# A change to a kernel

A Trainium2 kernel in raw Bass. Each change is traced through the code before it is run; then its result is given, and at the end why.

## The inputs

The reference program's inputs, by name, type and shape:

~~~text
x: float32 [6250, 64]
src: int32 [200000]
dst: int32 [200000]
edge_attr_64: float32 [200000, 64]
L0_gnn_Wl1: float32 [64, 64]
L0_gnn_bl1: float32 [64]
L0_gnn_Wr1: float32 [64, 64]
L0_gnn_br1: float32 [64]
L0_gnn_We1: float32 [64, 64]
L0_gnn_att1: float32 [64]
L0_gnn_bo1: float32 [64]
L0_gnn_Wl2: float32 [64, 64]
L0_gnn_bl2: float32 [64]
L0_gnn_Wr2: float32 [64, 64]
L0_gnn_br2: float32 [64]
L0_gnn_We2: float32 [64, 64]
L0_gnn_att2: float32 [64]
L0_gnn_bo2: float32 [64]
L0_gnn_Wskip: float32 [64, 64]
L0_gnn_bskip: float32 [64]
L1_gnn_eps: float32 []
L1_gnn_W1: float32 [64, 64]
L1_gnn_b1: float32 [64]
L1_gnn_W2: float32 [64, 64]
L1_gnn_b2: float32 [64]
L1_gnn_gamma: float32 [64]
L1_gnn_beta: float32 [64]
L2_gnn_qk_w: float32 [64, 64]
L2_gnn_qk_b: float32 [64]
L2_gnn_v_w: float32 [64, 64]
L2_gnn_v_b: float32 [64]
L2_gnn_o_w: float32 [64, 64]
L2_gnn_o_b: float32 [64]
L2_gnn_ln_g: float32 [64]
L2_gnn_ln_b: float32 [64]
L3_gnn_W1: float32 [64, 128]
L3_gnn_b1: float32 [128]
L3_gnn_W2: float32 [128, 64]
L3_gnn_b2: float32 [64]
~~~

## The kernel

This version passes the check below. Parts that the changes do not touch are left out, as marked.

~~~python
import concourse.bass as bass
from concourse import mybir
from contextlib import ExitStack
import numpy as np
F32 = mybir.dt.float32
BF16 = mybir.dt.bfloat16
I32 = mybir.dt.int32
I16 = mybir.dt.int16
ALU = mybir.AluOpType
ACT = mybir.ActivationFunctionType
AX = mybir.AxisListType
P = 128
# ... lines 13 to 23 left out
TG = 4
# ... lines 25 to 27 left out
HB = 2 * NT
HALF = P // 2
# ... lines 30 to 43 left out
NWC = -(-NW // P)
# ... lines 45 to 58 left out
    def sb(self, name, shape, dt=F32, ctx=None):
        return (ctx or self.ctx).enter_context(self.nc.sbuf_tensor(name, shape, dt))
    def ps(self, name, shape, dt=F32, ctx=None):
        return (ctx or self.ctx).enter_context(self.nc.psum_tensor(name, shape, dt))
    def sem(self, name):
        self.sems.append(self.held.enter_context(self.nc.semaphore(name)))
        return self.sems[-1]
def clear_gone(pool, k):
    for sem in k.gone_sems:
# ... lines 68 to 84 left out
def fill(pe, k, bank, products):
    for _ in range(products):
        pe.matmul(bank[:, 0:P], k.ones[:], k.ident[:], start=True, stop=True)
# ... lines 88 to 91 left out
def layer_norm(nc, k, tag, src, dst, tmp, st, relu_in=False, relu_out=False, add_to=None, filled=0):
# ... lines 93 to 96 left out
    with ExitStack() as own:
# ... lines 98 to 103 left out
        def _(dve):
            for j, (a, z) in enumerate(PARTS):
# ... lines 106 to 113 left out
            for j, (a, z) in enumerate(PARTS):
# ... lines 115 to 130 left out
        def _(act):
# ... lines 132 to 134 left out
            for j, (a, z) in enumerate(PARTS):
# ... lines 136 to 147 left out
def linear(nc, k, tag, h, w_d, width, out, ident, ring=None, rows_d=None, src_d=None, code_d=None):
# ... lines 149 to 151 left out
    last = len(groups) - 1
    with ExitStack() as own:
# ... lines 154 to 198 left out
        def _(act):
            for g, (a, z) in enumerate(groups):
# ... lines 201 to 206 left out
        def _(dve):
# ... lines 208 to 210 left out
            for g, (a, z) in enumerate(groups):
                dve.wait_ge(s_made, g + 1)
                dve.tensor_copy(out[:, a:z, 0:width], made[g % 2][:, 0:z - a, 0:width]).then_inc(s_out, 1)
class Counting:
    def __init__(self, k, ctx):
        sb = lambda n, s, d=F32: k.sb("adj_" + n, s, d, ctx)
        self.low = sb("low", [P, NCH + SPARE])
# ... lines 218 to 224 left out
        self.tiles = sb("tiles", [P, 2, NT, WT, WD], BF16)
class Ring:
    def __init__(self, k, tag, ctx):
        self.rows = k.sb(tag + "_rows", [P, RING, GC, D + 1], F32, ctx)
        self.idx = k.sb(tag + "_idx", [P, RING, GC], I32, ctx)
        sem = lambda n: k.ctx.enter_context(k.nc.semaphore(f"{tag}_{n}"))
# ... lines 231 to 235 left out
def store_rows(sp, ring, rows_d, xlr, s_evacuated):
    for a, z in PIECES:
        sp.wait_ge(s_evacuated, z)
        at = slice(a * TG, min(z * TG, NT))
        sp.dma_start(rows_d.rearrange("(t p) f -> p t f", p=P)[:, at, :], xlr[:, at, 0:D]).then_inc(ring.s_stored, 16)
# ... lines 241 to 255 left out
def store_right(eng, xr_d, xr3, empty_row, s_xr_out, parts, s_part=None):
    for n, (a, z) in enumerate(parts):
# ... lines 258 to 266 left out
def prologue(nc, k, ins, x, h, square, stats, vec, eps_sb, identb, iota_node, turns_sb, dst16_d, code_d, scr_d, mm_d, plan, xlr,
             ring, rows_d, xr_d):
    ident, ones = k.ident, k.ones
# ... lines 270 to 288 left out
    low, key, winbase, iota_lo, iota_key, wtab = (plan.low, plan.key, plan.winbase, plan.iota_lo, plan.iota_key,
# ... lines 290 to 293 left out
    with ExitStack() as own:
        sb = lambda n, sh, d=F32: k.sb("pro_" + n, sh, d, own)
# ... lines 296 to 329 left out
        first = sb("first", [P, NWC])
        last = sb("last", [P, NWC])
# ... lines 332 to 377 left out
        def _(act):
# ... lines 379 to 384 left out
            for j, (a, z) in enumerate(PARTS):
# ... lines 386 to 406 left out
            for level in range(3):
                for j, (a, z) in enumerate(PARTS):
# ... lines 409 to 418 left out
        def _(pe):
# ... lines 420 to 450 left out
            for j, what in enumerate((first, last)):
# ... lines 452 to 456 left out
        def _(pool):
# ... lines 458 to 480 left out
            def left_over(level):
                for j, (a, z) in enumerate(PARTS):
# ... lines 483 to 523 left out
        def edge_keys(dve):
# ... lines 525 to 529 left out
            dve.tensor_copy(low[:, 0:NCH], cond[:].bitcast(I32))
# ... lines 531 to 535 left out
        def normalize(dve):
# ... lines 537 to 543 left out
            for j, (a, z) in enumerate(PARTS):
# ... lines 545 to 599 left out
        def window_search(dve, a):
# ... lines 601 to 604 left out
            dve.tensor_tensor_reduce(junk[:], cond[:], down[:], 1.0, 0.0, ALU.mult, ALU.max, accum_out=first[:, a:a + 1])
# ... lines 606 to 608 left out
        def window_table(dve):
            dve.tensor_scalar(first[:], first[:], -1.0, BIG, ALU.mult, ALU.add)
# ... lines 611 to 614 left out
            dve.tensor_tensor(first[:], first[:], junk[:, 0:NWC], ALU.min)
            dve.drain()
            dve.tensor_tensor(last[:], last[:], first[:], ALU.subtract)
# ... lines 618 to 634 left out
        def _(dve):
# ... lines 636 to 639 left out
            dve.memset(ones[:], 1.0)
# ... lines 641 to 646 left out
            dve.memset(low[:, NCH:], 0.0)
# ... lines 648 to 659 left out
def gat_edges(nc, k, tag, ea_d, src_d, dst16_d, code_d, rows_d, xr_d, we_d, att_d, acc, top, ident,
              iota_node, turns_sb, plan, adj_d, second, xlr, rest, ring):
    names = ("masked", "message", "fifth", "relu", "score", "top", "weight", "turned", "evac", "sum", "acc",
             "topped", "olded")
    s = {n: k.sem(f"{tag}_{n}") for n in names}
    delay = {"masked": 0, "message": 0, "fifth": 0, "relu": 1, "score": 1, "top": 2, "weight": 2, "turned": 2, "evac": 2,
             "sum": 3, "acc": 4, "topped": 3, "olded": 2}
# ... lines 667 to 669 left out
    s_hot = [k.sem(f"{tag}_hot_{x}") for x in ("first", "even", "odd")]
    s_used = [k.sem(f"{tag}_used_{x}") for x in ("first", "even", "odd")]
# ... lines 672 to 684 left out
    with ExitStack() as own:
        sb = lambda n, sh, d=F32: k.sb(f"{tag}_{n}", sh, d, own)
# ... lines 687 to 712 left out
        def _(sp):
# ... lines 714 to 726 left out
            def group_parts(u, first=False):
                g = group_of(sp, pair, group, u)
                if not first:
# ... lines 730 to 732 left out
            def range_parts(u):
# ... lines 734 to 739 left out
                blocks = [sp.snap(half[0], min_val=0, max_val=HB), sp.snap(half[1], min_val=1, max_val=HB - 1)]
                for j in range(2):
                    sp.dma_start(xr[HALF * j:HALF * (j + 1), u, :],
                                 xr_d[bass.ds(blocks[j], 1), :, :]).then_inc(s_ld[u], 16)
# ... lines 744 to 776 left out
        def _(pool):
# ... lines 778 to 780 left out
            def gather(summed, u, filled):
                pool.wait_ge(s_id[u], filled * 32 + 16)
                pool.sem_inc(s_loaded, 1)
                pool.wait_ge(s["sum"], summed)
# ... lines 785 to 792 left out
            with pool.Fori(1, WOVEN) as i:
                for u in range(RING):
                    gather(count("sum", i * RING + u, RING), u, i)
            for u in range(ODD):
                gather(count("sum", WOVEN * RING + u, RING), u, WOVEN)
            freed, gone = pool.alloc_register(tag + "_pool_freed"), pool.alloc_register(tag + "_pool_gone")
            pool.reg_mov(freed, count("sum", TAIL, RING))
# ... lines 800 to 806 left out
        def _(dve):
            dve.sem_inc(s["sum"], FREE + 3)
# ... lines 809 to 850 left out
            def hot(slot, w):
                c = dve.snap(here, min_val=0, max_val=NCH + SPARE - 1)
                dve.tensor_scalar(plan.hot_lo[:, slot, :], plan.iota_lo[:], plan.low[:, bass.ds(c, 1)], None, ALU.is_equal)
# ... lines 854 to 866 left out
            def turn(i, woven):
                tiles = [dve.snap(r, min_val=0, max_val=IDLE) for r in carry]
                for u in range(TURN):
# ... lines 870 to 886 left out
                    dve.wait_ge(s["sum"], count("sum", step, 4))
# ... lines 888 to 909 left out
            def drained(u):
# ... lines 911 to 924 left out
                dve.wait_ge(s["sum"], count("sum", step, 4))
# ... lines 926 to 943 left out
        def _(act):
            for n in ("fifth", "weight", "evac"):
                act.sem_inc(s[n], FREE)
            if second:
                for level in range(3):
                    for j, (a, z) in enumerate(PARTS):
# ... lines 950 to 965 left out
            def visit(step, u, drained=False):
# ... lines 967 to 981 left out
                act.wait_ge(s["sum"], count("sum", step, 4))
# ... lines 983 to 1034 left out
        def _(pe):
# ... lines 1036 to 1061 left out
            def turn(i, woven, first=False):
                visits(i * RING, RING, i, woven, first)
            def visits(first_step, many, filled, woven, first=False, back=None, slot=0):
                for u in range(many):
# ... lines 1066 to 1090 left out
                    if not (first and u < 3):
# ... lines 1092 to 1097 left out
                        last.then_inc(s["sum"], 1)
# ... lines 1099 to 1117 left out
            for u in range(DRAIN):
# ... lines 1119 to 1134 left out
                if u < 3:
# ... lines 1136 to 1141 left out
                    last.then_inc(s["sum"], 1)
                count_edges(TAIL + u, counts[u % 2])
@phase
def gat_merge(nc, k, tag, acc, top, filled=0):
    s_diff, s_exp = k.sem(tag + "_merge_diff"), k.sem(tag + "_merge_exp")
    k.sems.append(k.adjacency_stored[0])
    with ExitStack() as own:
# ... lines 1149 to 1154 left out
        low, high, every = slice(0, HALF), slice(HALF, P), slice(0, P)
# ... lines 1156 to 1164 left out
        def _(dve):
            dve.memset(odd[:], CEIL)
            dve.drain()
            dve.tensor_copy(odd[low, 1:NT], tops[low, 0:NT - 1, 1])
# ... lines 1169 to 1175 left out
            dve.wait_ge(s_exp, 1)
            dve.tensor_tensor(wide[:, :, 0, :], wide[:, :, 0, :], scale(every, 0, 0), ALU.mult)
            dve.tensor_tensor(wide[low, 0:NT - 1, 1, :], wide[low, 0:NT - 1, 1, :], scale(low, 1, 1), ALU.mult)
            dve.tensor_tensor(wide[high, :, 1, :], wide[high, :, 1, :], scale(high, 1, 0), ALU.mult)
            dve.drain()
            dve.tensor_tensor(wide[low, 1:NT, 0, :], wide[low, 1:NT, 0, :], wide[low, 0:NT - 1, 1, :], ALU.add)
            dve.tensor_tensor(wide[high, :, 0, :], wide[high, :, 0, :], wide[high, :, 1, :], ALU.add)
        @block.scalar
        def _(act):
            act.wait_ge(s_diff, 1)
            act.activation(fall[:], fall[:], ACT.Exp).then_inc(s_exp, 1)
        if filled:
            @block.tensor
            def _(pe):
                pe.wait_ge(s_exp, 1)
                fill(pe, k, bank, filled)
def gat_mean(nc, k, acc, out, bias_sb, st, add=None):
# ... lines 1193 to 1207 left out
def propagate(nc, k, tag, adj_d, src, parts, out, deg, scale=None, eps_sb=None, bias=None, out_d=None):
# ... lines 1209 to 1213 left out
    W = 3 * D + 1
# ... lines 1215 to 1217 left out
    with ExitStack() as own:
# ... lines 1219 to 1264 left out
        def _(act):
            act.sem_inc(s_st, 2)
            for level in range(3):
                for j, (a, z) in enumerate(PARTS):
# ... lines 1269 to 1284 left out
        def _(dve):
# ... lines 1286 to 1290 left out
            for level in range(2):
                for j, (a, z) in enumerate(PARTS):
# ... lines 1293 to 1329 left out
def mlp(nc, k, tag, h, wa_d, hid, wb_d, bias_row, out, ident):
# ... lines 1331 to 1334 left out
    last = len(groups) - 1
    with ExitStack() as own:
# ... lines 1337 to 1352 left out
        def _(pe):
# ... lines 1354 to 1360 left out
            def first(g):
# ... lines 1362 to 1380 left out
            for g in range(1, last + 3):
                if g <= last:
                    turn(g)
                if 1 <= g <= last + 1:
                    first(g - 1)
# ... lines 1386 to 1388 left out
        def _(act):
            for g, (a, z) in enumerate(groups):
# ... lines 1391 to 1396 left out
        def _(dve):
# ... lines 1398 to 1406 left out
            for g, (a, z) in enumerate(groups):
# ... lines 1408 to 1417 left out
def batch_norm(nc, k, z, h, x, ones, gb_d):
# ... lines 1419 to 1422 left out
    with ExitStack() as own:
        sb = lambda n, s: k.sb("bn_" + n, s, F32, own)
# ... lines 1425 to 1476 left out
        def _(pe):
            for j in range(2):
                pe.wait_ge(s_sq, j + 1)
                pe.matmul(tot[:, 64 * j:64 * j + D], ones[:], sums[:, j, :], start=True, stop=True).then_inc(s_mm, 1)
            pe.wait_ge(s_row, 1)
            pe.matmul(bp[:, 0:2 * D], ones[0:1, :], row[:].rearrange("o a f -> o (a f)"), start=True, stop=True).then_inc(s_bp, 1)
# ... lines 1483 to 1487 left out
        def _(act):
            for j, (a, b) in enumerate(PARTS):
# ... lines 1490 to 1493 left out
@phase
def keys_and_values(nc, k, h, w_d, keys, values, ident):
    s_w, s_one, s_turned, s_ht, s_keys, s_vals, s_kout, s_vout = (
        k.sem("kv_" + x) for x in ("w", "one", "turned", "ht", "keys", "values", "keys_out", "values_out"))
    groups = tile_groups()
    last = len(groups) - 1
    with ExitStack() as own:
        wk = k.sb("kv_wk", [D + 1, 2, D], F32, own)
        wv = k.sb("kv_wv", [D + 1, D], F32, own)
        ht = k.sb("kv_ht", [D + 1, 2, TG * P], F32, own)
        turned = [k.ps(f"kv_tp{j}", [P, TG * P], F32, own) for j in range(2)]
        kp = [k.ps(f"kv_kp{j}", [P, TG * P], F32, own) for j in range(2)]
        vp = [k.ps(f"kv_vp{j}", [P, 512], F32, own) for j in range(2)]
        block = own.enter_context(nc.Block())
        @block.gpsimd
        def _(pool):
            clear_gone(pool, k)
        @block.sync
        def _(sp):
            for j in range(2):
                sp.dma_start(wk[:, j, :], w_d[:, 0:D]).then_inc(s_w, 16)
            sp.dma_start(wv[:], w_d[:, D:2 * D]).then_inc(s_w, 16)
        @block.tensor
        def _(pe):
            def turn(g):
                a, z = groups[g]
                if g >= 2:
                    pe.wait_ge(s_ht, g - 1)
                for t in range(a, z):
                    op = pe.transpose(turned[g % 2][0:D, (t - a) * P:(t - a + 1) * P], h[:, t, :], ident[:])
                op.then_inc(s_turned, 1)
            def apply(g):
                a, z = groups[g]
                n = (z - a) * P
                pe.wait_ge(s_ht, g + 1)
                if g >= 2:
                    pe.wait_ge(s_kout, g - 1)
                    pe.wait_ge(s_vout, g - 1)
                    pe.nop(nofuse=True)
                pe.matmul(kp[g % 2][:, 0:n], wk[:].rearrange("p a f -> p (a f)"), ht[:, g % 2, 0:n],
                          start=True, stop=True).then_inc(s_keys, 1)
                for t in range(a, z):
                    op = pe.matmul(vp[g % 2][:, (t - a) * D:(t - a + 1) * D], ht[:, g % 2, (t - a) * P:(t - a + 1) * P],
                                   wv[:], start=True, stop=True)
                op.then_inc(s_vals, 1)
            turn(0)
            fill(pe, k, kp[1], 10)
            pe.wait_ge(s_w, 48)
            pe.wait_ge(s_one, 1)
            for g in range(1, last + 1):
                turn(g)
                apply(g - 1)
            apply(last)
        @block.scalar
        def _(act):
            for g, (a, z) in enumerate(groups):
                act.wait_ge(s_turned, g + 1)
                if g >= 2:
                    act.wait_ge(s_vals, g - 1)
                n = (z - a) * P
                act.activation(ht[0:D, g % 2, 0:n], turned[g % 2][0:D, 0:n], ACT.Copy).then_inc(s_ht, 1)
        @block.vector
        def _(dve):
            dve.memset(ht[D:D + 1, :, :], 1.0).then_inc(s_one, 1)
            for g, (a, z) in enumerate(groups):
                n = (z - a) * P
                dve.wait_ge(s_keys, g + 1)
                dve.tensor_copy(keys[:, a:z, :].rearrange("p t n -> p (t n)"), kp[g % 2][:, 0:n]).then_inc(s_kout, 1)
                dve.wait_ge(s_vals, g + 1)
                dve.tensor_copy(values[:, a:z, :].rearrange("p t f -> p (t f)"), vp[g % 2][:, 0:(z - a) * D]
                                ).then_inc(s_vout, 1)
@phase
def attention(nc, k, adj_d, keys, values, out, ident, ones):
    GT = 4
    GROUPS = NT // GT
    LAST = NT - GROUPS * GT
    W = GT * P
    U = 2 * W
    END = NT - 1
    UNITS = END // 2
# ... lines 1574 to 1586 stand in the diff
        fold = k.sb("at_fold", [P, D], F32, own)
        pick = k.sb("at_pick", [P, 1], F32, own)
        five = k.sb("at_five", [P, 1], F32, own)
        minus = k.sb("at_minus", [P, 1], F32, own)
        ask = k.sb("at_ask", [P, 2, GT, P], F32, own)
        adj = k.sb("at_adj", [P, GT, NT * P], BF16, own)
        ex = k.sb("at_ex", [P, ES, GT, 2, P], F32, own)
# ... lines 1594 to 1600 stand in the diff
        sps = [k.ps(f"at_s{j}", [P, U], F32, own) for j in range(2)]
        vps = [k.ps(f"at_v{j}", [P, W], F32, own) for j in range(2)]
        dps = k.ps("at_d", [P, W], F32, own)
        fps = k.ps("at_f", [P, W], F32, own)
        block = own.enter_context(nc.Block())
        @block.gpsimd
        def _(pool):
            clear_gone(pool, k)
        folded = fps[:, 0:GT * (D + 1)].rearrange("p (a f) -> p a f", f=D + 1)
        def units_in(tiles):
            return UNITS if tiles == GT else FEW
        def end_score(tiles):
            return fps[:, W - tiles * P:W]
        def blocks(u, tiles):
            if tiles == GT:
                return [(2 * u + h, h, slice(0, GT)) for h in range(2)]
            return [(2 * GT * u + 2 * q + h, h, slice(q, q + 1)) for q in range(GT) for h in range(2)]
        def turned_unit(bank):
            return bank[:].rearrange("p (h a d) -> p a h d", h=2, d=P)
# ... lines 1620 to 1636 stand in the diff
        def _(sp):
            def group(g, tiles):
                for p in range(NPC):
                    sp.wait_ge(s_weight, units_of(g, (4 * p + 3 if p < NPC - 1 else UNITS) - (UNITS + 1)))
                    at = slice(p * PIECE * P, ((p + 1) * PIECE if p < NPC - 1 else NT) * P)
                    sp.dma_start(adj[:, 0:tiles, at], adj_d[bass.ds(g * GT, tiles), :, at].rearrange("a p f -> p a f")
                                 ).then_inc(s_in[p], 16)
            def ask_next(g, slot, tiles=GT):
                sp.wait_ge(s_score, units_of(g - 2, UNITS))
                sp.nop(nofuse=True)
                sp.dma_start(ask[:, slot, 0:tiles, :], keys[:, bass.ds(g * GT, tiles), :]).then_inc(s_ask[slot], 16)
            for slot in range(2):
                sp.dma_start(ask[:, slot, :, :], keys[:, slot * GT:slot * GT + GT, :]).then_inc(s_ask[slot], 16)
            group(0, GT)
            with sp.Fori(0, GROUPS // 2 - 1) as i:
                ask_next(i * 2 + 2, 0)
                group(i * 2 + 1, GT)
                ask_next(i * 2 + 3, 1)
                group(i * 2 + 2, GT)
            ask_next(GROUPS, 0, LAST)
            group(GROUPS - 1, GT)
            group(GROUPS, LAST)
        @block.tensor
        def _(pe):
            pe.sem_inc(s_score, AHEAD)
            pe.sem_inc(s_value, AHEAD)
            pe.sem_inc(s_ones, AHEAD)
            pe.wait_ge(s_set, 1)
            def score(g, u, tiles, odd):
                if u == UNITS:
                    if tiles == GT:
                        pe.wait_ge(s_out, g + 1)
                    pe.matmul(end_score(tiles), keys[0:D, END, :], ask[0:D, odd, 0:tiles, :].rearrange("p a n -> p (a n)"),
                              start=True, stop=True).then_inc(s_score, 1)
                    return
                if u < 2:
# ... lines 1673 to 1679 stand in the diff
                    pe.wait_ge(s_low, lows_of(g, u - 2))
                for c, h, at in blocks(u, tiles):
                    rows = slice(h * D, h * D + D)
                    last = pe.matmul(sps[u % 2][:, h * W + at.start * P:h * W + at.stop * P], keys[rows, c, :], ask[rows, odd, 0:tiles, :].rearrange("p a n -> p (a n)"),
                                     start=True, stop=True)
                last.then_inc(s_score, 1)
            def value(g, u, tiles, odd):
                w = tiles * P
                if u == 0:
                    pe.wait_ge(s_evac, g + 1)
                pe.wait_ge(s_weight, units_of(g, units_in(tiles) if u == UNITS else u))
                if u == UNITS:
                    for h in range(2):
                        at = slice(h * w // 2, (h + 1) * w // 2)
                        last = pe.matmul(vps[odd][h * D:h * D + D, at], values[:, END, :], wt_end[:, at], start=False, stop=True)
                else:
                    for c, h, at in blocks(u, tiles):
                        last = pe.matmul(vps[odd][h * D:h * D + D, 0:w], values[:, c, :], wt[:, u % WS, at, h, :],
                                         start=(c < 2), stop=False)
                last.then_inc(s_value, 1)
            def total(g, jj, tiles):
# ... lines 1701 to 1716 stand in the diff
                for h in range(4):
                    at = slice(h * w // 4, (h + 1) * w // 4)
                    last = pe.matmul(dps[32 * h:32 * h + 32, at], ones[:, 0:32], wt_end[:, at], start=False, stop=True)
                last.then_inc(s_ones, 1)
# ... lines 1721 to 1727 stand in the diff
                    last = pe.matmul(folded[:, a, D:D + 1], dens[:, at], pick[:], start=True, stop=True)
                last.then_inc(s_fold, 1)
            def close(g, odd):
                for u in range(UNITS + 1 - LAG, UNITS + 1):
                    value(g, u, GT, odd)
            def group(g, turn, tiles, odd, first=False):
                pe.wait_ge(s_ask[odd], turn * 16 + 16)
                n = units_in(tiles)
                for u in range(n):
# ... lines 1737 to 1750 stand in the diff
                score(g, UNITS, tiles, odd)
                if tiles == GT:
                    value(g, UNITS - LAG, tiles, odd)
            group(0, 0, GT, 0, True)
            with pe.Fori(0, GROUPS // 2 - 1) as i:
                group(i * 2 + 1, i, GT, 1)
                group(i * 2 + 2, i + 1, GT, 0)
            group(GROUPS - 1, GROUPS // 2 - 1, GT, 1)
# ... lines 1759 to 1766 stand in the diff
            fill(pe, k, sps[0], 12)
        @block.scalar
        def _(act):
            act.sem_inc(s_exp, AHEAD)
            act.sem_inc(s_low, AHEAD)
            act.sem_inc(s_evac, 2)
            act.wait_ge(s_set, 1)
            def evacuate(g, tiles, odd):
# ... lines 1775 to 1781 stand in the diff
                act.activation(dens[:, 0:w], dps[:, 0:w], ACT.Copy).then_inc(s_evac, 1)
            def direct(g, u):
                act.wait_ge(s_score, units_of(g, u))
                act.wait_ge(s_weight, back(g, u, ES))
                act.activation(ex[:, u % ES, :, :, :], turned_unit(sps[u % 2]), ACT.Exp, scale=1.0 / 8.0).then_inc(s_exp, 1)
            def direct_end(g, tiles):
                act.wait_ge(s_score, units_of(g, units_in(tiles)))
                act.wait_ge(s_weight, units_of(g - 1, UNITS))
                act.activation(ex_end[:, 0:tiles * P], end_score(tiles), ACT.Exp, scale=1.0 / 8.0).then_inc(s_exp, 1)
            def low(g, u):
                act.wait_ge(s_score, units_of(g, u))
                act.wait_ge(s_weight, back(g, u, ES))
                act.activation(ex[:, u % ES, :, :, :], turned_unit(sps[u % 2]), ACT.Relu, bias=five[:], scale=1.0 / 8.0).then_inc(s_low, 1)
            def late(g, u):
# ... lines 1796 to 1810 stand in the diff
            with act.Fori(0, GROUPS // 2 - 1) as i:
# ... lines 1812 to 1830 stand in the diff
            dve.tensor_tensor(fold[:], ident[:, 0:D], ident[:, D:P], ALU.add)
            dve.tensor_reduce(pick[:], ident[:].rearrange("p (a b) -> p a b", b=32)[:, :, 0], AX.X, ALU.add)
            dve.memset(five[:], 5.0)
            dve.memset(minus[:], -5.0)
            dve.drain().then_inc(s_set, 1)
            dve.sem_inc(s_weight, AHEAD)
            dve.sem_inc(s_out, 1)
            dve.sem_inc(s_fold, 1)
            def clip(g, u):
                e = flat(ex[:, u % ES])
                dve.wait_ge(s_exp, directs_of(g, u))
# ... lines 1842 to 1848 stand in the diff
                    return adj[:, :, 2 * u * P:2 * (u + 1) * P]
                return adj[:, 0, 2 * GT * u * P:2 * GT * (u + 1) * P].rearrange("p (q d) -> p q d", q=GT)
            def weigh(g, u, tiles):
                piece = u // 4 if tiles == GT else u
                view = lambda s: s.rearrange("p a h d -> p a (h d)")
# ... lines 1854 to 1859 stand in the diff
                else:
                    dve.wait_ge(s_late, lows_of(g, u) - AHEAD)
                    dve.scalar_tensor_tensor(w, e, HIGH, a, ALU.min, ALU.mult).then_inc(s_weight, 1)
            def weigh_end(g, tiles):
# ... lines 1864 to 1878 stand in the diff
                dve.drain()
                dve.reciprocal(den[:, 1, 0:tiles], den[:, 0, 0:tiles])
                dve.drain()
# ... lines 1882 to 1917 stand in the diff
        @block.vector
        def _(dve):
            if scale is not None:
                dve.tensor_tensor(y[:], y[:], scale[:].unsqueeze(1).to_broadcast([P, NT, D]), ALU.mult)
                dve.drain()
                dve.tensor_tensor(y[:], y[:], shift[:].unsqueeze(1).to_broadcast([P, NT, D]), ALU.add)
                dve.drain()
            dve.tensor_tensor(x[:], x[:], y[:], ALU.add)
@phase
def degree_scale(nc, k, deg, dinv):
    s_d, s_r = k.sem("deg_plus"), k.sem("deg_root")
    with nc.Block() as block:
        @block.gpsimd
        def _(pool):
            clear_gone(pool, k)
        @block.vector
        def _(dve):
            dve.tensor_scalar(deg[:, 0:NT], deg[:, 0:NT], 1.0, None, ALU.add).then_inc(s_d, 1)
            dve.wait_ge(s_r, 1)
            dve.reciprocal(dinv[:, 0:NT], dinv[:, 0:NT])
        @block.scalar
        def _(act):
            act.wait_ge(s_d, 1)
            act.activation(dinv[:, 0:NT], deg[:, 0:NT], ACT.Sqrt).then_inc(s_r, 1)
STAGE = "full"
def build(nc, ins, out_d, stage):
    ctx = ExitStack()
    with ctx:
        k = Kit(nc, ctx)
        dram = lambda n, s, d: nc.dram_tensor(n, s, d).ap()
        rows_d = dram("rows_scr", (NP, ROW), F32)
        xr_d = dram("xr_scr", (HB + 1, HALF, XR), BF16)
        dst16_d = dram("dst16_scr", (EP,), I16)
        code_d = dram("code_scr", (VTAB,), I16)
        scr_d = dram("table_scr", (2 * NGP,), F32)
        mm_d = dram("chunk_scr", (2 * NCC * P,), F32)
        adj_d = dram("adj_scr", (NT, P, NT * P), BF16)
        node = lambda n, c, w=D, d=F32: k.sb(n, [P, NT, w], d, c)
        x = node("x_sb", ctx)
        h = node("h_sb", ctx)
        ident = k.sb("ident", [P, P])
        ones = k.sb("ones", [P, P])
        identb = k.sb("identb", [P, P], BF16)
        iota_node = k.sb("iota_node", [P, HB])
        turns = k.sb("turns", [P, 1], I32)
        stats = k.sb("stats", [P, 4, NT + 1])
        vec = {n: k.sb("v_" + n, [P, D]) for n in ("bo1", "bo2", "ln_g", "ln_b", "gcn_b2")}
        eps_sb = k.sb("v_eps", [P, 1])
        k.ones, k.ident = ones, ident
        def norm(tag, src, dst, **kw):
            with ExitStack() as own:
                layer_norm(nc, k, tag, src, dst, node(tag + "_tmp", own), stats, **kw)
        with ExitStack() as lay:
            plan = Counting(k, lay)
            g = node("g_sb", lay)
            for n in (1, 2):
                tag = f"gat{n}"
                with ExitStack() as edges:
                    acc = k.sb(tag + "_acc", [P, HB, D + 1], F32, edges)
                    xlr = acc[:].rearrange("p b f -> p (b f)")[:, 0:NT * 2 * D].rearrange("p (t f) -> p t f", f=2 * D)
                    ring = Ring(k, tag, edges)
                    if n == 1:
                        prologue(nc, k, ins, x, h, g, stats, vec, eps_sb, identb, iota_node, turns, dst16_d, code_d, scr_d, mm_d,
                                 plan, xlr, ring, rows_d, xr_d)
                    else:
                        linear(nc, k, tag + "_lin", g, ins["wlr2"], 2 * D, xlr, ident, ring, rows_d, ins["src_g"], code_d)
                    top = k.sb(tag + "_top", [P, HB], F32, edges)
                    gat_edges(nc, k, tag, ins["ea"], ins["src_g"], dst16_d.rearrange("(g e) -> g e", e=GE), code_d,
                              rows_d, xr_d, ins[f"we{n}"], ins[f"att{n}"], acc, top, ident, iota_node, turns, plan, adj_d, n - 1,
                              xlr, g, ring)
                    gat_merge(nc, k, tag, acc, top, 66 * (n - 1))
                    if n == 1:
                        gat_mean(nc, k, acc, g, vec["bo1"], stats)
                    else:
                        with ExitStack() as own:
                            skip = node("skip", own)
                            linear(nc, k, "skip", h, ins["wskip"], D, skip, ident)
                            gat_mean(nc, k, acc, g, vec["bo2"], stats, skip)
                if n == 1:
                    if stage == "gat1":
# ... lines 1998 to 2013 left out
        batch_norm(nc, k, z, h, x, ones, ins["gin_gb"])
# ... lines 2015 to 2018 left out
        with ExitStack() as own:
# ... lines 2020 to 2022 left out
            attention(nc, k, adj_d, keys, values, z, ident, ones)
# ... lines 2024 to 2104 left out
~~~

## The check

Each version is built for the chip and then run in the instruction-level simulator with its race detector on. The run must end, and the outputs must be finite and agree with the reference within bounds. A version can fail by a data race, a semaphore race, a deadlock, NaN or inf, wrong values, a read of memory that it has not written, or a refusal by the build. The simulator fills memory that was never written with NaN and refuses most reads of bytes that still belong to an earlier tile.

## Change 1, to the kernel above

~~~diff
--- before.py
+++ after.py
@@ -1574,13 +1574,13 @@
     FEW = END // (2 * GT)
     PIECE = 8
     NPC = END // PIECE
-    ES, WS, TS = 4, 6, 4
+    ES, WS = 4, 6
     LAG = 4
     AHEAD = 64
     LOW, HIGH = float(np.exp(-5.0)), float(np.exp(5.0))
     s_set, s_ask = k.sem("at_set"), [k.sem(f"at_ask{j}") for j in range(2)]
     s_in = [k.sem(f"at_in{j}") for j in range(NPC)]
-    s_low, s_late, s_sum, s_ones = (k.sem("at_" + n) for n in ("low", "late", "sum", "ones"))
+    s_low, s_late, s_ones = (k.sem("at_" + n) for n in ("low", "late", "ones"))
     s_score, s_exp, s_clip, s_weight, s_value, s_evac, s_fold, s_out = (
         k.sem("at_" + n) for n in ("score", "exp", "clipped", "weight", "value", "evac", "folded", "out"))
     with ExitStack() as own:
@@ -1594,7 +1594,6 @@
         ex_end = k.sb("at_ex_end", [P, W], F32, own)
         wt = k.sb("at_wt", [P, WS, GT, 2, P], F32, own)
         wt_end = k.sb("at_wt_end", [P, W], F32, own)
-        two = k.sb("at_two", [P, TS, GT, 2, P], F32, own)
         sums = k.sb("at_sums", [P, W], F32, own)
         dens = k.sb("at_dens", [P, W], F32, own)
         den = k.sb("at_den", [P, 2, GT], F32, own)
@@ -1620,17 +1619,15 @@
         def flat(unit):
             return unit.rearrange("p a h d -> p (a h d)")
         def is_direct(u):
-            return u % 4 == 3
+            return u % 2 == 1
         def units_of(g, u):
             return g * (UNITS + 1) + (u + 1 + AHEAD)
         def lows_of(g, u):
-            return g * (UNITS // 4 * 3) + ((u // 4 * 3 + u % 4) + 1 + AHEAD)
+            return g * (UNITS // 2) + (u // 2 + 1 + AHEAD)
         def directs_of(g, u):
-            return g * (UNITS // 4 + 1) + (u // 4 + 1 + AHEAD)
-        def sums_of(g, j):
-            return g * (UNITS // 2) + (j + 1)
+            return g * (UNITS // 2 + 1) + (u // 2 + 1 + AHEAD)
         def ones_of(g, jj):
-            return g * (UNITS // 4 + 1) + (jj + 1 + AHEAD)
+            return g * (UNITS // 2 + 1) + (jj + 1 + AHEAD)
         def back(g, u, slots):
             return units_of(g, u - slots) if u >= slots else units_of(g, u + UNITS - slots - (UNITS + 1))
         @block.sync
@@ -1673,7 +1670,7 @@
                     if u == 0:
                         pe.wait_ge(s_low, lows_of(g, UNITS - 2 - UNITS))
                     else:
-                        pe.wait_ge(s_exp, directs_of(g, UNITS - 1) - (UNITS // 4 + 1))
+                        pe.wait_ge(s_exp, directs_of(g, UNITS - 1) - (UNITS // 2 + 1))
                 elif is_direct(u - 2):
                     pe.wait_ge(s_exp, directs_of(g, u - 2))
                 else:
@@ -1701,16 +1698,10 @@
                 w = tiles * P
                 if jj == 0:
                     pe.wait_ge(s_evac, g + 2)
-                if tiles == GT:
-                    pe.wait_ge(s_sum, sums_of(g, 2 * jj + 1))
-                    for i in range(4):
-                        last = pe.matmul(dps[32 * i:32 * i + 32, 0:w], ones[:, 0:32],
-                                         two[:, (2 * jj + i // 2) % TS, :, i % 2, :], start=(jj == 0), stop=False)
-                else:
-                    pe.wait_ge(s_sum, sums_of(g, jj))
-                    for i in range(2 * GT):
-                        last = pe.matmul(dps[32 * (i % 4):32 * (i % 4) + 32, 0:w], ones[:, 0:32],
-                                         two[:, jj % TS, i // 2, i % 2, :], start=(jj == 0 and i < 4), stop=False)
+                for n, (c, h, at) in enumerate(blocks(2 * jj, tiles) + blocks(2 * jj + 1, tiles)):
+                    u = 2 * jj + (n >= len(blocks(0, tiles)))
+                    last = pe.matmul(dps[32 * (n % 4):32 * (n % 4) + 32, 0:w], ones[:, 0:32], wt[:, u % WS, at, h, :],
+                                     start=(jj == 0 and n < 4), stop=False)
                 last.then_inc(s_ones, 1)
             def total_end(tiles):
                 w = tiles * P
@@ -1721,7 +1712,7 @@
             def turn_back(g, tiles):
                 pe.wait_ge(s_evac, g + 3)
                 pe.wait_ge(s_out, g + 1)
-                pe.wait_ge(s_exp, directs_of(g, UNITS if tiles == GT else 4 * (FEW // 4)))
+                pe.wait_ge(s_exp, directs_of(g, UNITS if tiles == GT else FEW))
                 for a in range(tiles):
                     at = slice(a * P, a * P + P)
                     pe.matmul(folded[:, a, 0:D], sums[:, at], fold[:], start=True, stop=True)
@@ -1737,14 +1728,13 @@
                     score(g, u, tiles, odd)
                     if u >= LAG:
                         value(g, u - LAG, tiles, odd)
-                        if tiles == GT and (u - LAG) % 4 == 1 and u - LAG >= 5:
-                            total(g, (u - LAG) // 4 - 1, tiles)
+                        if (u - LAG) % 2 == 1:
+                            total(g, (u - LAG) // 2, tiles)
                     elif not first:
                         value(g - 1, u + UNITS + 1 - LAG, GT, 1 - odd)
-                        if u == 0:
-                            total(g - 1, UNITS // 4 - 2, GT)
+                        if u == LAG - 2:
+                            total(g - 1, UNITS // 2 - 1, GT)
                         if u == LAG - 1:
-                            total(g - 1, UNITS // 4 - 1, GT)
                             total_end(GT)
                     if u == (9 if tiles == GT else n - 1) and not first:
                         turn_back(g - 1, GT)
@@ -1759,8 +1749,8 @@
             group(GROUPS, GROUPS // 2, LAST, 0)
             for u in range(FEW - LAG, FEW):
                 value(GROUPS, u, LAST, 0)
-            for jj in range(FEW // 2):
-                total(GROUPS, jj, LAST)
+                if u % 2 == 1:
+                    total(GROUPS, u // 2, LAST)
             value(GROUPS, UNITS, LAST, 0)
             total_end(LAST)
             turn_back(GROUPS, LAST)
@@ -1775,7 +1765,7 @@
                 w = tiles * P
                 last = UNITS if tiles == GT else FEW
                 act.wait_ge(s_value, units_of(g, last))
-                act.wait_ge(s_ones, ones_of(g, UNITS // 4 if tiles == GT else FEW // 2))
+                act.wait_ge(s_ones, ones_of(g, (UNITS if tiles == GT else FEW) // 2))
                 act.wait_ge(s_fold, g + 1)
                 act.nop(nofuse=True)
                 act.activation(sums[:, 0:w], vps[odd][:, 0:w], ACT.Copy)
@@ -1796,15 +1786,11 @@
                 act.wait_ge(s_low, lows_of(g, u))
                 act.activation(flat(ex[:, u % ES]), flat(ex[:, u % ES]), ACT.Exp, bias=minus[:]).then_inc(s_late, 1)
             def group(g, odd, first=False):
-                for u in range(0, UNITS, 4):
+                for u in range(0, UNITS, 2):
                     low(g, u)
-                    low(g, u + 1)
+                    direct(g, u + 1)
                     late(g, u)
-                    low(g, u + 2)
-                    late(g, u + 1)
-                    direct(g, u + 3)
-                    late(g, u + 2)
-                    if u == 4 and not first:
+                    if u == 2 and not first:
                         evacuate(g - 1, GT, 1 - odd)
                 direct_end(g, GT)
             group(0, 0, True)
@@ -1812,19 +1798,13 @@
                 group(i * 2 + 1, 1)
                 group(i * 2 + 2, 0)
             group(GROUPS - 1, 1)
-            low(GROUPS, 0)
-            low(GROUPS, 1)
-            late(GROUPS, 0)
-            low(GROUPS, 2)
-            late(GROUPS, 1)
-            direct(GROUPS, 3)
-            late(GROUPS, 2)
-            low(GROUPS, 4)
-            evacuate(GROUPS - 1, GT, 1)
-            low(GROUPS, 5)
-            late(GROUPS, 4)
+            for u in range(0, FEW, 2):
+                low(GROUPS, u)
+                direct(GROUPS, u + 1)
+                late(GROUPS, u)
+                if u == 2:
+                    evacuate(GROUPS - 1, GT, 1)
             direct_end(GROUPS, LAST)
-            late(GROUPS, 5)
             evacuate(GROUPS, LAST, 0)
         @block.vector
         def _(dve):
@@ -1842,7 +1822,7 @@
                 dve.tensor_scalar(e, e, HIGH, LOW, ALU.min, ALU.max).then_inc(s_clip, 1)
             def clip_end(g, tiles):
                 e = ex_end[:, 0:tiles * P]
-                dve.wait_ge(s_exp, directs_of(g, UNITS if tiles == GT else 4 * (FEW // 4)))
+                dve.wait_ge(s_exp, directs_of(g, UNITS if tiles == GT else FEW))
                 dve.tensor_scalar(e, e, HIGH, LOW, ALU.min, ALU.max).then_inc(s_clip, 1)
             def near(u, tiles):
                 if tiles == GT:
@@ -1854,6 +1834,7 @@
                 w, e, a = view(wt[:, u % WS]), view(ex[:, u % ES]), near(u, tiles)
                 dve.wait_ge(s_in[piece], g * 16 + 16)
                 dve.wait_ge(s_value, back(g, u, WS))
+                dve.wait_ge(s_ones, ones_of(g, (u - WS) // 2) if u >= WS else ones_of(g - 1, (u + UNITS - WS) // 2))
                 if is_direct(u):
                     dve.wait_ge(s_clip, directs_of(g, u) - AHEAD)
                     dve.tensor_tensor(w, e, a, ALU.mult).then_inc(s_weight, 1)
@@ -1864,15 +1845,10 @@
                 view = lambda s: s[:, 0:tiles * P].rearrange("p (a d) -> p a d", d=P)
                 dve.wait_ge(s_in[NPC - 1], g * 16 + 16)
                 dve.wait_ge(s_value, units_of(g - 1, UNITS))
-                dve.wait_ge(s_ones, ones_of(g - 1, UNITS // 4))
-                dve.wait_ge(s_clip, directs_of(g, UNITS if tiles == GT else 4 * (FEW // 4)) - AHEAD)
+                dve.wait_ge(s_ones, ones_of(g - 1, UNITS // 2))
+                dve.wait_ge(s_clip, directs_of(g, UNITS if tiles == GT else FEW) - AHEAD)
                 dve.tensor_tensor(view(wt_end[:]), view(ex_end[:]), adj[:, 0:tiles, END * P:NT * P], ALU.mult
                                   ).then_inc(s_weight, 1)
-            def join(g, j):
-                dve.wait_ge(s_weight, units_of(g, 2 * j + 1))
-                jj = j // 2
-                dve.wait_ge(s_ones, ones_of(g, jj - 2) if j >= TS else ones_of(g, jj + UNITS // 4 - 2 - (UNITS // 4 + 1)))
-                dve.tensor_tensor(flat(two[:, j % TS]), flat(wt[:, 2 * j % WS]), flat(wt[:, (2 * j + 1) % WS]), ALU.add).then_inc(s_sum, 1)
             def finish(g, tiles):
                 dve.wait_ge(s_fold, g + 2)
                 dve.tensor_scalar(den[:, 0, 0:tiles], folded[:, 0:tiles, D], 1e-30, None, ALU.max)
@@ -1882,36 +1858,24 @@
                 dve.tensor_tensor(out[:, bass.ds(g * GT, tiles), :], folded[:, 0:tiles, 0:D],
                                   den[:, 1, 0:tiles].unsqueeze(2).to_broadcast([P, tiles, D]), ALU.mult).then_inc(s_out, 1)
             def group(g, first=False):
-                for u in range(0, UNITS, 4):
+                for u in range(0, UNITS, 2):
+                    clip(g, u + 1)
                     weigh(g, u, GT)
-                    if u:
-                        join(g, u // 2 - 1)
                     weigh(g, u + 1, GT)
-                    clip(g, u + 3)
-                    weigh(g, u + 2, GT)
-                    join(g, u // 2)
-                    weigh(g, u + 3, GT)
-                    if u == 12 and not first:
+                    if u == 14 and not first:
                         finish(g - 1, GT)
                 clip_end(g, GT)
-                join(g, UNITS // 2 - 1)
                 weigh_end(g, GT)
             group(0, True)
             with dve.Fori(1, GROUPS) as g:
                 group(g)
-            weigh(GROUPS, 0, LAST)
-            weigh(GROUPS, 1, LAST)
-            clip(GROUPS, 3)
-            weigh(GROUPS, 2, LAST)
-            join(GROUPS, 0)
-            weigh(GROUPS, 3, LAST)
-            weigh(GROUPS, 4, LAST)
-            join(GROUPS, 1)
+            for u in range(0, FEW, 2):
+                clip(GROUPS, u + 1)
+                weigh(GROUPS, u, LAST)
+                weigh(GROUPS, u + 1, LAST)
             clip_end(GROUPS, LAST)
-            weigh(GROUPS, 5, LAST)
+            weigh_end(GROUPS, LAST)
             finish(GROUPS - 1, GT)
-            join(GROUPS, 2)
-            weigh_end(GROUPS, LAST)
             finish(GROUPS, LAST)
 def add_wide(nc, k, x, y, scale=None, shift=None, relu=False):
     with nc.Block() as block:
~~~

### Trace

1. The hunks, in order.
 - Constants: `TS`, `s_sum` and the SBUF buffer `two` go (4·4·2·128·4 = 16 KiB per partition freed).
 - Counters: `is_direct` becomes odd units. `lows_of`, `directs_of` and `ones_of` are rescaled to `UNITS // 2`, and `sums_of` goes.
 - `score`: the wait for u = 1 uses the new stride.
 - `total`: reads `wt` slots for two units and writes bank `dps`.
 - `turn_back`: the index of its `s_exp` wait changes.
 - PE `group` and tail: the places where `total` is called change.
 - ACT: `evacuate` waits for a new `s_ones` index, and the order of `low`, `direct`, `late` and `evacuate` changes.
 - DVE: `weigh` gains an `s_ones` wait, `join` goes, and `clip`, `finish` and the tail are reordered.

2. Sizes. NT is defined in lines left out, but the removed code fixes what is needed. The old tail handled units 0 to 5 in `weigh`, so FEW = 6 = END // 8. The old ACT loop `range(0, UNITS, 4)` touched u + 3, so UNITS is a multiple of 4. END therefore lies in 48..55 and UNITS = 24. Six units of eight blocks must cover the tail, so END = 48, NT = 49, GROUPS = 12, LAST = 1.

3. `lows_of` and `directs_of`. A full group has 12 lows and 12 directs plus the end, so strides 12 and 13 match the code. `lows_of(g, -2)` is 12g + 64, all lows of earlier groups, which frees `sps[0]` from unit 22. `directs_of(g, 23) - 13` is 13(g−1) + 76, the 12th direct of the group before, which frees `sps[1]`. For the tail, `directs_of(12, FEW)` has index 3 after directs 1, 3, 5 at indices 0, 1, 2, so it is the end. These counts agree.

4. `total` operands. For GT, `blocks(2jj)` gives two and `blocks(2jj+1)` two, so n runs 0..3 over the four 32-partition strips of `dps`. `start=(jj == 0 and n < 4)` opens each strip once. For LAST, 16 blocks run with `n % 4`, and `len(blocks(0, tiles))` = 8 splits the units. The operands are SBUF into PSUM with 128 or 512 columns, legal for TensorE.

5. Does `total` know that its `wt` slots are filled? The removed `s_sum` wait is gone, and no `s_weight` wait replaces it there. In the loop, `value(g, u - LAG, ...)` with odd u − LAG precedes it on the same queue, and that call waits for `units_of(g, u)` on `s_weight`. Weights of both units are then complete. This closes by the wait in `value`.

6. How often does `total` run per full group? In the PE loop, u = 4..23 gives u − LAG = 0..19. Odd values 1, 3, ..., 19 call `total(g, 0)` to `total(g, 9)`. After the loop, `value(g, UNITS - LAG, ...)` is value 20, with no `total`.
 The next group, in its `elif not first` branch, runs value 21 at u = 0, value 22 at u = 1, value 23 at u = 2 and value 24 at u = 3. At u = 2, `if u == LAG - 2` calls `total(g - 1, UNITS // 2 - 1, GT)`, which is index 11. At u = 3 `total_end` runs.
 Index 10, units 20 and 21, is called nowhere. The old code had a call at `u == 0`, and the diff removes it.

7. What does that do to `s_ones`? It starts at 64 by `pe.sem_inc(s_ones, AHEAD)`. Group 0 adds 10 from its loop, 1 from index 11 and 1 from `total_end`: 76. Each is one `last.then_inc(s_ones, 1)`. `ones_of` uses a stride of `UNITS // 2 + 1` = 13, so 77 is expected.

8. Who waits for 77? ACT in group 1, at u = 2, runs `evacuate(0, GT, 0)`: `act.wait_ge(s_ones, ones_of(g, (UNITS if tiles == GT else FEW) // 2))` is `ones_of(0, 12)` = 0 + 13 + 64 = 77. Can a later increment from PE supply it? The next is `total(1, 0)` at u = 5 of group 1. It begins, for jj = 0, with `pe.wait_ge(s_evac, g + 2)` = 3. `s_evac` starts at 2 and its third increment is the end of `evacuate(0)`. So PE waits for ACT and ACT for PE.

9. Does everything reach that point? DVE in group 0: `weigh(0, 6)` waits for `ones_of(0, 0)` = 65, given by `total(0, 0)` after `score(0, 5)`; that score needs only direct 3. Unit 8 needs 66 from u = 7, whose score needs direct 5, which waits for weight 1. Unit 23 needs `ones_of(0, 8)` = 73. All are supplied.
 In group 1, `weigh(1, 0)` needs `ones_of(0, 9)` = 74, `weigh(1, 2)` needs 75 and `weigh(1, 4)` needs 76. Index 11 and `total_end` give 75 and 76. `weigh(1, 6)` needs `ones_of(1, 0)` = 78, and DVE stops too.
 PE gets through `score(1, 5)` because ACT issues `direct(1, 3)` before `evacuate(0)`. Values 0 and 1 of group 1 need weights already made. The other waits of `evacuate(0)` are met: `s_value` reaches 89 with value 24, and `s_fold` starts at 1.

10. Could a race come first? `wt` slots 2 and 3 (units 20, 21) are read by `value` alone, which `back(g, u, WS)` guards. For slots 4 and 5, `weigh(1, 4)` waits for 76, after index 11 has read them. No earlier unordered pair appears. ACT's `late` is ordered behind `s_low`, and `clip` behind `s_exp`.

11. The rest, briefly. In the tail, `total` runs for indices 0, 1, 2, and `total_end` makes 4, matching `ones_of(12, 3)`. `finish(GROUPS - 1)` moves after `weigh_end`; its read of `folded` comes after ACT's read of the end score by way of `s_exp` and `s_clip`. Both lie beyond the stall.

12. Weighing. The missing `total(g, 10)` would also leave units 20 and 21 out of the denominators, a wrong value, but no output gets that far. The count falls one short in group 0, and the only engine that could raise it waits on the engine that needs it. This holds on every schedule. The forecast is a hang in group 1: ACT in `evacuate(0)`, PE at `total(1, 0)`, DVE at `weigh(1, 6)`.

Verdict before the run: it deadlocks (chance of passing: 2 in 100).

### Result

The version deadlocked.

~~~text
DeadlockException: Deadlock detected!
simulate(): machine quiescent with 22 timeline(s) still parked — deadlock:
  Core 0: PE waits for ACT, ACT waits for PE.
  The program has branches, so an instruction said to be still to come may never run.
  Core 0: PE is stuck at I-13196 (Matmult, kernel.py:1703): at_evac (Sem220) is 2 and must be >= 3. ACT I-14358 (Activation, kernel.py:1772) would add 1, but comes 2 instructions after I-14356, where ACT is stuck; 4 more instructions would add to it.
  Core 0: ACT is stuck at I-14356 (EventSemaphore, just before kernel.py:1771): at_ones (Sem196) is 76 and must be >= 77. PE I-13153 (Matmult, kernel.py:1703) adds 1 on each pass of its loop, and PE is stuck in that loop at I-13196; 41 more instructions would add to it.
  Core 0: SP is stuck at I-12823 (EventSemaphore, just before kernel.py:1644): at_score (Sem195) is 95 and must be >= 114. PE I-13120 (Matmult, kernel.py:1680) adds 1 on each pass of its loop, and
~~~

## Trying a fix

Step 6 found it and steps 7 and 8 the cycle: `at_ones` 76 against ACT's 77, `at_evac` 2 against PE's 3, both at the predicted waits. The repair must supply index 10 once units 20 and 21 are weighed; after value 21 is the earliest such place.

~~~diff
--- before.py
+++ after.py
@@ -1733,6 +1733,6 @@
                     elif not first:
                         value(g - 1, u + UNITS + 1 - LAG, GT, 1 - odd)
-                        if u == LAG - 2:
-                            total(g - 1, UNITS // 2 - 1, GT)
+                        if u % 2 == 0:
+                            total(g - 1, (u + UNITS + 1 - LAG) // 2, GT)
                         if u == LAG - 1:
                             total_end(GT)
~~~

Values 21 and 23, at u = 0 and 2, are now followed by totals 10 and 11, so a full group adds 12 + 1 = 13 to `s_ones`. Each total follows the weight wait of its value, and `weigh(g, 2)` now counts the read of slots 2 and 3. The tail keeps 3 + 1. The remaining risk is a second fault in the reordered tail or `finish`, where the recount finds none. Chance of passing: 90 in 100.

The patched version passed the check.

The run confirms that the program now ends with values in bounds, and the recount holds: index 10 follows value 21 and index 11 value 23. The patch cures the fault and adds no wait; no printed part of the change is given up. The `LAST` group runs the same branch for group 11, so no other place needs mending. The patched version was not run on a chip.

## Why change 1 failed

The rule comes from the code: each full group must raise `s_ones` as often as the stride of `ones_of`, `UNITS // 2 + 1`, assumes, one call per pair of units and one for the end. Before the change, the calls at `u == 0` and `u == LAG - 1` in the next group's first visits supplied the last two `total` indices of the old, shorter count, 4 and 5, before `total_end` added the one for the end.

A chip would be harmed too: the waits are real instructions, and the Trainium skill's page on debugging hangs lists unsatisfiable semaphore waits as a cause of hangs. A chip run: not run.

The trace in hindsight. The verdict was right, and so were the places forecast for ACT and PE. Steps 6 to 8 decided it.

Step 9 is right that `weigh(1, 6)` needs 78 but false in "and DVE stops too", which has DVE stop there, and step 12 repeats "DVE at `weigh(1, 6)`". DVE stops earlier, at `clip(1, 5)`: it needs `directs_of(1, 5)` = 13 + 3 + 64 = 80 on `s_exp`, but ACT is held in `evacuate(0)` after `direct(1, 3)`, at 79. That DVE position follows from the code; the printed message does not reach DVE.

Step 2's inferred UNITS = 24 is supported by SP's wait for 114 = 25 + 25 + 64. The wrong denominators of step 12 share the omission; the patched version, which calls index 10, lacks it.

To carry over. When a change re-times calls that increment a semaphore inside a software pipeline split over two groups, list every index called in the loop and in the next group's first visits, and compare their number with the stride that the waits assume.
